# Start of the layer-0 expert slots and length of the opening phase in the fused attention-and-experts stage

A Trainium2 kernel in raw Bass, reviewed for correctness before it was run.

## The reference

~~~python
import numpy as np
import jax
import jax.numpy as jnp
def _softmax(x, axis=-1):
    return jax.nn.softmax(x, axis=axis)
def _gelu(x):
    return jax.nn.gelu(x, approximate=True)
def _silu(x):
    return jax.nn.silu(x)
def _sigmoid(x):
    return jax.nn.sigmoid(x)
def _layernorm(x, axis=-1, eps=1e-05):
    m = jnp.mean(x, axis=axis, keepdims=True)
    v = jnp.var(x, axis=axis, keepdims=True)
    return (x - m) / jnp.sqrt(v + eps)
def _scatter_add(tgt, idx, src, axis=0):
    return tgt.at[idx].add(src)
def _segment_sum(src, seg, n):
    return jax.ops.segment_sum(src, seg, n)
kernel_name = 'mk_adj_ffn_d2_adj_r2_a1138b'
def setup_inputs(seed: int=0):
    np.random.seed(seed)
    _w = jnp.asarray
    def _rec_inputs():
        import jax
        import jax.numpy as jnp
        _gk = jax.random.key(seed)
        x = -0.0002928 + 1 * jax.random.normal(jax.random.fold_in(_gk, 1), (128, 64, 128), jnp.float32)
        _a = jax.random.bernoulli(jax.random.fold_in(_gk, 2), 0.125, (128, 64, 64))
        _a = jnp.logical_or(_a, jnp.swapaxes(_a, -1, -2))
        _a = jnp.logical_or(_a, jnp.eye(64, dtype=bool))
        adj = _a.astype(jnp.int32)
        return (x, adj)
    x, adj = _rec_inputs()
    def _L0_gnn_setup():
        import jax, jax.numpy as jnp
        import numpy as np
        NEG_BIG = -9000000000000000.0
        key = jax.random.key(seed)
        k1, k2, k3, k4 = jax.random.split(key, 4)
        B, N, FIN, FOUT = (8, 1024, 128, 128)
        inp = jax.random.normal(k1, (B, N, FIN), dtype=jnp.float32)
        adj = jax.random.randint(k2, (B, N, N), 0, 2, dtype=jnp.int32)
        W = jax.random.normal(k3, (FIN, FOUT), dtype=jnp.float32) * (1.414 / np.sqrt(FIN))
        a = jax.random.normal(k4, (2 * FOUT, 1), dtype=jnp.float32) * 0.1
        return {'input': inp, 'adj': adj, 'W': W, 'a': a}
    _L0_gnn_all = _L0_gnn_setup()
    _L0_gnn_in = {k: v for k, v in _L0_gnn_all.items() if k in ('W', 'a')}
    del _L0_gnn_all
    def _L0_ffn_setup():
        import jax, jax.numpy as jnp
        import numpy as np
        B, S, D, H, E, K = (8, 4096, 128, 512, 8, 2)
        key = jax.random.key(seed)
        ks = jax.random.split(key, 7)
        s_in = 1.0 / np.sqrt(D)
        s_hid = 1.0 / np.sqrt(H)
        return {'x': jax.random.normal(ks[0], (B, S, D), dtype=jnp.float32), 'Wg': jax.random.uniform(ks[1], (E, D), jnp.float32, -s_in, s_in), 'bg': jax.random.uniform(ks[2], (E,), jnp.float32, -s_in, s_in), 'W1': jax.random.uniform(ks[3], (E, H, D), jnp.float32, -s_in, s_in), 'b1': jax.random.uniform(ks[4], (E, H), jnp.float32, -s_in, s_in), 'W2': jax.random.uniform(ks[5], (E, D, H), jnp.float32, -s_hid, s_hid), 'b2': jax.random.uniform(ks[6], (E, D), jnp.float32, -s_hid, s_hid)}
    _L0_ffn_all = _L0_ffn_setup()
    _L0_ffn_in = {k: v for k, v in _L0_ffn_all.items() if k in ('Wg', 'bg', 'W1', 'b1', 'W2', 'b2')}
    del _L0_ffn_all
    def _L1_gnn_setup():
        import jax, jax.numpy as jnp
        import numpy as np
        OUT = 128
        NUM_LAYERS = 3
        def _gru_cell(inp, h, w_ih, w_hh, b_ih, b_hh):
            gi = inp @ w_ih.T + b_ih
            gh = h @ w_hh.T + b_hh
            i_r, i_z, i_n = jnp.split(gi, 3, axis=-1)
            h_r, h_z, h_n = jnp.split(gh, 3, axis=-1)
            r = jax.nn.sigmoid(i_r + h_r)
            z = jax.nn.sigmoid(i_z + h_z)
            n = jnp.tanh(i_n + r * h_n)
            return (1.0 - z) * n + z * h
        key = jax.random.key(seed)
        ks = jax.random.split(key, 8)
        B, N, D = (32, 256, 128)
        x = jax.random.normal(ks[0], (B, N, D), dtype=jnp.float32)
        adj = jax.random.randint(ks[1], (B, N, N), 0, 2, dtype=jnp.int32)
        s = 1.0 / np.sqrt(OUT)
        weight = jax.random.uniform(ks[2], (NUM_LAYERS, OUT, OUT), jnp.float32, -s, s)
        w_ih = jax.random.uniform(ks[3], (3 * OUT, OUT), jnp.float32, -s, s)
        w_hh = jax.random.uniform(ks[4], (3 * OUT, OUT), jnp.float32, -s, s)
        b_ih = jax.random.uniform(ks[5], (3 * OUT,), jnp.float32, -s, s)
        b_hh = jax.random.uniform(ks[6], (3 * OUT,), jnp.float32, -s, s)
        return {'x': x, 'adj': adj, 'weight': weight, 'w_ih': w_ih, 'w_hh': w_hh, 'b_ih': b_ih, 'b_hh': b_hh}
    _L1_gnn_all = _L1_gnn_setup()
    _L1_gnn_in = {k: v for k, v in _L1_gnn_all.items() if k in ('weight', 'w_ih', 'w_hh', 'b_ih', 'b_hh')}
    del _L1_gnn_all
    def _L1_ffn_setup():
        import jax, jax.numpy as jnp
        import numpy as np
        D_MODEL = 128
        N_EXPERTS = 16
        HIDDEN = 256
        SCALE = 0.02
        key = jax.random.key(seed)
        ks = jax.random.split(key, 5)
        x = jax.random.normal(ks[0], (4, 4096, D_MODEL), dtype=jnp.float32)
        gate_w = jax.random.normal(ks[1], (D_MODEL, N_EXPERTS), dtype=jnp.float32) * SCALE
        gate_b = jnp.zeros((N_EXPERTS,), dtype=jnp.float32)
        w1 = jax.random.normal(ks[2], (N_EXPERTS, D_MODEL, HIDDEN), dtype=jnp.float32) * SCALE
        w2 = jax.random.normal(ks[3], (N_EXPERTS, D_MODEL, HIDDEN), dtype=jnp.float32) * SCALE
        w3 = jax.random.normal(ks[4], (N_EXPERTS, HIDDEN, D_MODEL), dtype=jnp.float32) * SCALE
        return {'x': x, 'gate_w': gate_w, 'gate_b': gate_b, 'w1': w1, 'w2': w2, 'w3': w3}
    _L1_ffn_all = _L1_ffn_setup()
    _L1_ffn_in = {k: v for k, v in _L1_ffn_all.items() if k in ('gate_w', 'gate_b', 'w1', 'w2', 'w3')}
    del _L1_ffn_all
    return {'x': x, 'adj': adj, 'L0_gnn_W': _L0_gnn_in['W'], 'L0_gnn_a': _L0_gnn_in['a'], 'L0_ffn_Wg': _L0_ffn_in['Wg'], 'L0_ffn_bg': _L0_ffn_in['bg'], 'L0_ffn_W1': _L0_ffn_in['W1'], 'L0_ffn_b1': _L0_ffn_in['b1'], 'L0_ffn_W2': _L0_ffn_in['W2'], 'L0_ffn_b2': _L0_ffn_in['b2'], 'L1_gnn_weight': _L1_gnn_in['weight'], 'L1_gnn_w_ih': _L1_gnn_in['w_ih'], 'L1_gnn_w_hh': _L1_gnn_in['w_hh'], 'L1_gnn_b_ih': _L1_gnn_in['b_ih'], 'L1_gnn_b_hh': _L1_gnn_in['b_hh'], 'L1_ffn_gate_w': _L1_ffn_in['gate_w'], 'L1_ffn_gate_b': _L1_ffn_in['gate_b'], 'L1_ffn_w1': _L1_ffn_in['w1'], 'L1_ffn_w2': _L1_ffn_in['w2'], 'L1_ffn_w3': _L1_ffn_in['w3']}
def reference(x, adj, L0_gnn_W, L0_gnn_a, L0_ffn_Wg, L0_ffn_bg, L0_ffn_W1, L0_ffn_b1, L0_ffn_W2, L0_ffn_b2, L1_gnn_weight, L1_gnn_w_ih, L1_gnn_w_hh, L1_gnn_b_ih, L1_gnn_b_hh, L1_ffn_gate_w, L1_ffn_gate_b, L1_ffn_w1, L1_ffn_w2, L1_ffn_w3):
    import jax
    import jax.numpy as jnp
    def _L0_gnn_ref(input, adj, W, a):
        import jax, jax.numpy as jnp
        import numpy as np
        NEG_BIG = -9000000000000000.0
        alpha = 0.2
        h = jnp.matmul(input, W)
        F = h.shape[-1]
        a1, a2 = (a[:F, 0], a[F:, 0])
        s1 = jnp.einsum('bnf,f->bn', h, a1)
        s2 = jnp.einsum('bnf,f->bn', h, a2)
        e = s1[:, :, None] + s2[:, None, :]
        e = jax.nn.leaky_relu(e, negative_slope=alpha)
        e = jnp.where(adj > 0, e, NEG_BIG)
        attention = jax.nn.softmax(e, axis=2)
        h_prime = jnp.matmul(attention, h)
        return jax.nn.elu(h_prime)
    def _L0_ffn_ref(x, Wg, bg, W1, b1, W2, b2):
        import jax, jax.numpy as jnp
        import numpy as np
        B, S, D, H, E, K = (8, 4096, 128, 512, 8, 2)
        gate_scores = jnp.einsum('bsd,ed->bse', x, Wg) + bg
        topk_scores, topk_idx = jax.lax.top_k(gate_scores, K)
        topk_probs = jax.nn.softmax(topk_scores, axis=-1)
        combine = jnp.sum(topk_probs[..., None] * jax.nn.one_hot(topk_idx, E, dtype=x.dtype), axis=-2)
        out = jnp.zeros_like(x)
        for e in range(E):
            h = jax.nn.relu(jnp.einsum('bsd,hd->bsh', x, W1[e]) + b1[e])
            y = jnp.einsum('bsh,dh->bsd', h, W2[e]) + b2[e]
            out = out + combine[..., e:e + 1] * y
        return out
    def _L1_gnn_ref(x, adj, weight, w_ih, w_hh, b_ih, b_hh):
        import jax, jax.numpy as jnp
        import numpy as np
        OUT = 128
        NUM_LAYERS = 3
        def _gru_cell(inp, h, w_ih, w_hh, b_ih, b_hh):
            gi = inp @ w_ih.T + b_ih
            gh = h @ w_hh.T + b_hh
            i_r, i_z, i_n = jnp.split(gi, 3, axis=-1)
            h_r, h_z, h_n = jnp.split(gh, 3, axis=-1)
            r = jax.nn.sigmoid(i_r + h_r)
            z = jax.nn.sigmoid(i_z + h_z)
            n = jnp.tanh(i_n + r * h_n)
            return (1.0 - z) * n + z * h
        A = (adj != 0).astype(x.dtype)
        h = x
        L = weight.shape[0]
        for i in range(L):
            m = jnp.einsum('bnd,de->bne', h, weight[i])
            aggr = jnp.einsum('bst,bsd->btd', A, m)
            h = _gru_cell(aggr, h, w_ih, w_hh, b_ih, b_hh)
        return h
    def _L1_ffn_ref(x, gate_w, gate_b, w1, w2, w3):
        import jax, jax.numpy as jnp
        import numpy as np
        D_MODEL = 128
        N_EXPERTS = 16
        HIDDEN = 256
        SCALE = 0.02
        n_experts = w1.shape[0]
        logits = jnp.einsum('bsd,de->bse', x, gate_w) + gate_b
        probs = jax.nn.softmax(logits, axis=-1)
        top_probs, top_idx = jax.lax.top_k(probs, 2)
        top_probs = top_probs / jnp.sum(top_probs, axis=-1, keepdims=True)
        dispatch = jnp.sum(jax.nn.one_hot(top_idx, n_experts, dtype=x.dtype) * top_probs[..., None], axis=-2)
        h1 = jnp.einsum('bsd,edh->bseh', x, w1)
        h2 = jnp.einsum('bsd,edh->bseh', x, w2)
        hidden = jax.nn.silu(h1) * h2
        expert_out = jnp.einsum('bseh,eho->bseo', hidden, w3)
        return jnp.einsum('bseo,bse->bso', expert_out, dispatch)
    x = x + _L0_gnn_ref(_layernorm(x, axis=-1), adj, L0_gnn_W, L0_gnn_a)
    x = x + _L0_ffn_ref(_layernorm(x, axis=-1), L0_ffn_Wg, L0_ffn_bg, L0_ffn_W1, L0_ffn_b1, L0_ffn_W2, L0_ffn_b2)
    x = x + _L1_gnn_ref(_layernorm(x, axis=-1), adj, L1_gnn_weight, L1_gnn_w_ih, L1_gnn_w_hh, L1_gnn_b_ih, L1_gnn_b_hh)
    x = x + _L1_ffn_ref(_layernorm(x, axis=-1), L1_ffn_gate_w, L1_ffn_gate_b, L1_ffn_w1, L1_ffn_w2, L1_ffn_w3)
    return x
_drawn_inputs = setup_inputs
def setup_inputs(seed=0):
    import zlib
    import numpy as np
    out = dict(_drawn_inputs(seed))
    spreads = {'L1_ffn_gate_b': (0.0, 0.8)}
    factors = {'L0_ffn_b1': 2.709,
     'L1_ffn_gate_w': 8.0,
     'L1_ffn_w1': 8.0,
     'L1_ffn_w2': 8.0,
     'L1_ffn_w3': 8.0}
    for name, (base, spread) in spreads.items():
        noise = np.random.default_rng([zlib.crc32(name.encode()), seed]).standard_normal(out[name].shape)
        drawn = base * np.exp(spread * noise) if base else spread * noise
        out[name] = jnp.asarray(drawn.astype(out[name].dtype))
    for name, factor in factors.items():
        out[name] = (out[name] * factor).astype(out[name].dtype)
    return out
~~~

## The kernel before

This version passed the check below.

Parts that the change does not touch are left out, as marked.

~~~python
import concourse.bass as bass
from concourse import mybir
from contextlib import ExitStack
F32 = mybir.dt.float32
BF16 = mybir.dt.bfloat16
I32 = mybir.dt.int32
U32 = mybir.dt.uint32
ALU = mybir.AluOpType
ACT = mybir.ActivationFunctionType
AX = mybir.AxisListType
P = 128
GRAPHS, N, D = 128, 64, 128
TOKENS = GRAPHS * N
NT = TOKENS // P
G = 4
NG = NT // G
GN = G * P
PAIR = 2
UNROLL = 8
TURN = 4
PACK, BITS = 4, 4
LEAD = 2
SPREAD = 4
KNOWN = 80
HELD = 4
FLIGHTS = 2 * UNROLL
DOUBLE = 2 * P
FOUR = 4
DOUBLES = 56
SINGLES = 24
FIRST_SLOT = 21
EARLY = 5
OUT_BUFFERS = 8
NEG = -float(1 << 55)
EPS = 1e-5
E0, H0 = 8, 512
E1, H1 = 16, 256
TOPK = 2
LAYERS = 3
REGION = TOKENS + P
ROW = D + 1
class Steps:
    def __init__(self, sem, names):
        self.sem, self.names = sem, names.split()
    def upto(self, name, s):
        return s * len(self.names) + (self.names.index(name) + 1)
def wait(eng, steps, name, s):
    if type(s) is int and s < 0:
        return
    eng.wait_ge(steps.sem, steps.upto(name, s))
def alone(eng, c):
    eng.nop(nofuse=True)
def behind(at, n):
    return type(at.s) is not int or at.s >= n
class At:
    def __init__(self, i, j):
        self.i, self.j = i, j
        self.s = 2 * i + j if type(i) is int else (i * 2 + j if j >= 0 else i * 2 - (-j))
        self.b = j % 2
        k = j // 2
        self.half = i + k if type(i) is int or k >= 0 else i - (-k)
    def back(self, n):
        return self.s - n
def prev(at):
    return At(at.i, at.j - 1)
def tiles_of(experts):
    most = (TOKENS * TOPK - experts) // P + experts
    return -(-most // 8) * 8
def words_of(experts):
    return tiles_of(experts) // PACK
def program(nc, x, adj, gat_w, gat_wT, gat_a2, gate0_w, gate0_b, w1, b1, w2, b2,
            gnn_wT, w_ihT, w_hhT, b_ih, b_hh, gate1_w, gate1_b, w12, w3, out):
    with ExitStack() as ctx:
        def sb(name, shape, dt=F32):
            return ctx.enter_context(nc.sbuf_tensor(name, shape, dt))
        c = Shared()
        c.semaphore = lambda name: ctx.enter_context(nc.semaphore(name))
        c.queue0 = nc.dram_tensor("queue0", (E0 * (REGION + P), ROW), F32, kind="Internal").ap()
        c.queue1 = nc.dram_tensor("queue1", (E1 * (REGION + P), ROW), F32, kind="Internal").ap()
        c.result0 = nc.dram_tensor("result0", (TOPK * TOKENS + 2 * E0 * P, D), F32, kind="Internal").ap()
        c.result1 = nc.dram_tensor("result1", (TOPK * TOKENS + 2 * E1 * P, D), F32, kind="Internal").ap()
        c.x = sb("x_res", [P, NT, D])
        c.ident = sb("ident", [P, P])
        c.before = sb("before", [P, P], BF16)
        c.ones = sb("ones", [P, P], BF16)
        c.iota_e = sb("iota_e", [P, E1 + 1])
        c.region = sb("region", [P, E1 + 1])
        c.carry = sb("carry", [P, E1])
        c.ids = sb("ids", [P, TOPK, NT], I32)
        c.prob = sb("prob", [P, TOPK, NT])
        c.half_neg = sb("half_neg", [P, G])
        c.pad = sb("pad", [P, 2 * E1, ROW])
        c.iota_j = sb("iota_j", [P, PACK])
        c.digit = sb("digit", [P, PACK])
        c.tile_row = sb("tile_row", [1, tiles_of(E1)], I32)
        c.tile_words = sb("tile_words", [1, LEAD + words_of(E1) + PACK], I32)
        c.carry_i = sb("carry_i", [1, E1], I32)
        c.gnn_w = sb("gnn_w", [D, LAYERS * D])
        c.w_ih = sb("w_ih_sb", [D, 3 * D])
        c.w_hh = sb("w_hh_sb", [D, 3 * D])
        c.w_agg = sb("w_agg", [D, LAYERS, 3 * D])
        c.b_ih = sb("b_ih_sb", [D, 3])
        c.b_hh = sb("b_hh_sb", [D, 3])
        c.gate1_w = sb("gate1_w_sb", [D, E1])
        c.gate1_b = sb("gate1_b_sb", [P, E1])
        c.filled = ctx.enter_context(nc.semaphore("filled"))
        c.half_made = ctx.enter_context(nc.semaphore("half_made"))
        c.pad_made = ctx.enter_context(nc.semaphore("pad_made"))
        c.constants_made = ctx.enter_context(nc.semaphore("constants_made"))
        c.landed = [[ctx.enter_context(nc.semaphore(f"landed{b}_{q}")) for q in range(SPREAD)] for b in range(TURN)]
        c.landed_before = [[0] * SPREAD for b in range(TURN)]
        c.sent = [ctx.enter_context(nc.semaphore(f"sent{k}")) for k in range(UNROLL)]
        c.sent_before = [0] * UNROLL
        c.sent_first = [ctx.enter_context(nc.semaphore(f"sent_first{k}")) for k in range(UNROLL)]
        c.iota_single = sb("iota_single", [P, SINGLES])
        c.step_double = sb("step_double", [P, FOUR])
        c.step_single = sb("step_single", [P, SINGLES])
        c.rows = [sb(f"rows{q}", [P, TOPK, G, ROW]) for q in range(TURN)]
        c.slots = [sb(f"slots{q}", [P, TOPK, G], U32) for q in range(TURN)]
        c.xq = [sb(f"xq{k}", [P, PAIR, ROW]) for k in range(HELD)]
        c.arrived = [ctx.enter_context(nc.semaphore(f"e1_arrived{k}")) for k in range(HELD)]
        c.gap = sb("gap", [P, NT])
        c.edges = [sb(f"edges{b}", [P, G, P]) for b in range(2)]
        c.den = sb("den", [P, NT])
        c.prob_step = ctx.enter_context(nc.semaphore("prob_step"))
        table1 = table_buffers(nc, ctx, "t1_", E1)
        c.y = [sb(f"g_y{b}", [P, G, TOPK, D]) for b in range(2)]
        c.adj = [sb(f"g_adj{b}", [P, G, N], I32) for b in range(2)]
        c.group_arrived = [ctx.enter_context(nc.semaphore(f"group_arrived{b}")) for b in range(2)]
        with ExitStack() as stage:
            up = stage.enter_context(nc.sbuf_tensor("w1_sb", [D, E0 * H0], F32))
            down = stage.enter_context(nc.sbuf_tensor("w2_sb", [P, E0 * H0], F32))
            up_b = stage.enter_context(nc.sbuf_tensor("b1_sb", [P, E0 * H0 // P], F32))
            down_b = stage.enter_context(nc.sbuf_tensor("b2_sb", [P, E0 * D], F32))
            weights, small_weights = ((up, w1), (down, w2)), (
                (up_b[:], b1), (down_b[:], b2.partition_broadcast(P)), (c.gnn_w[:], gnn_wT), (c.w_ih[:], w_ihT),
                (c.w_hh[:], w_hhT), (c.b_ih[:], b_ih), (c.b_hh[:], b_hh), (c.gate1_w[:], gate1_w),
                (c.gate1_b[:], gate1_b.partition_broadcast(P)))
            gat_and_experts(nc, c, x, adj, gat_w, gat_wT, gat_a2, gate0_w, gate0_b, weights, small_weights, up_b, down_b)
            groups_landed(c)
        with ExitStack() as stage:
            up = stage.enter_context(nc.sbuf_tensor("w12_sb", [D, E1 * 2 * H1], F32))
            down = stage.enter_context(nc.sbuf_tensor("w3_sb", [P, E1 * H1], F32))
            gru_and_routing(nc, c, adj, ((up, w12), (down, w3)), table1)
            groups_landed(c)
            y = [g for g in c.y]
            for q in range(TURN):
                flat = c.rows[q][:].rearrange("p k t r -> p (k t r)")
                y.append(flat[:, 0:G * TOPK * D].rearrange("p (t k d) -> p t k d", t=G, k=TOPK))
            for b in range(OUT_BUFFERS - len(y)):
                y.append(stage.enter_context(nc.sbuf_tensor(f"o_y{b}", [P, G, TOPK, D], F32)))
            finish = Finish(nc, ctx, c, out, y)
            experts(nc, c, 1, c.queue1, c.result1, E1, H1 // P, up, down, None, None, table1, (NG - 2, NG - 1), None,
                    finish)
class Shared:
    pass
def make_constants(pool, c):
    pool.memset(c.half_neg[:], -0.5).then_inc(c.half_made, 1)
    pool.memset(c.ident[:], 0.0).then_inc(c.filled, 1)
    pool.memset(c.before[:], 1.0).then_inc(c.filled, 1)
    pool.memset(c.ones[:], 1.0)
    for q in range(PACK):
        pool.memset(c.digit[:, q:q + 1], float(1 << (BITS * q)))
    pool.memset(c.tile_words[:], 0)
    pool.iota(c.iota_e[:], pattern=[[1, E1 + 1]], base=0, channel_multiplier=0,
              allow_small_or_imprecise_dtypes=True)
    pool.iota(c.region[:], pattern=[[REGION, E1 + 1]], base=0, channel_multiplier=0,
              allow_small_or_imprecise_dtypes=True)
    pool.iota(c.iota_single[:], pattern=[[1, SINGLES]], base=0, channel_multiplier=0,
              allow_small_or_imprecise_dtypes=True)
    pool.iota(c.step_double[:], pattern=[[DOUBLE, FOUR]], base=0, channel_multiplier=0,
              allow_small_or_imprecise_dtypes=True)
    pool.iota(c.step_single[:], pattern=[[P, SINGLES]], base=0, channel_multiplier=0,
              allow_small_or_imprecise_dtypes=True)
    pool.iota(c.iota_j[:], pattern=[[1, PACK]], base=0, channel_multiplier=PACK,
              allow_small_or_imprecise_dtypes=True)
    for k in range(TOPK):
# ... lines 178 to 332 left out
def table_buffers(nc, ctx, prefix, experts_n):
    def sb(name, shape, dt=F32):
        return ctx.enter_context(nc.sbuf_tensor(prefix + name, shape, dt))
    def sem(name):
        return ctx.enter_context(nc.semaphore(prefix + name))
# ... lines 338 to 473 left out
class TokenTables:
    def __init__(self, nc, ctx, c, experts_n):
        def sb(name, shape, dt=F32):
            return ctx.enter_context(nc.sbuf_tensor("tt_" + name, shape, dt))
        def sem(name):
            return c.semaphore("tt_" + name)
# ... lines 480 to 522 left out
    def doubles_2(self, v, c):
# ... lines 524 to 534 left out
        v.drain()
    def doubles_3(self, v, c, batch):
        n = self.n
        passed, weighed, row = self.passed[:, 0:FOUR, :], self.weighed[:, 0:FOUR, 0:n - 1], self.row[:, 0:FOUR]
        at = slice(batch * FOUR, (batch + 1) * FOUR)
        v.tensor_tensor(self.delta[:, 0:n - 1], self.base[:, 1:n], self.base[:, 0:n - 1], ALU.subtract)
        v.tensor_reduce(self.expert[:, 0:FOUR], passed, AX.X, ALU.add)
# ... lines 542 to 547 left out
        with self.exact():
            v.tensor_reduce(self.words[:, batch:batch + 1], self.expert[:, 0:FOUR], AX.X, ALU.add)
        v.drain()
        v.scalar_tensor_tensor(out=self.rows[:, at], in0=row, scalar=self.base[:, 0:1], in1=c.step_double[0:1, :],
# ... lines 552 to 614 left out
def gat_and_experts(nc, c, x, adj, gat_w, gat_wT, gat_a2, gate_w, gate_b, weights, small_weights, up_b, down_b):
    with ExitStack() as ctx:
        def sb(name, shape, dt=F32):
            return ctx.enter_context(nc.sbuf_tensor("a_" + name, shape, dt))
        def pb(name, shape, dt=F32):
            return ctx.enter_context(nc.psum_tensor("a_" + name, shape, dt))
        def sem(name):
            return c.semaphore("a_" + name)
# ... lines 623 to 629 left out
        pairs = DOUBLES + SINGLES // PAIR
        turns = -(-(pairs + 2 + FIRST_SLOT) // FOUR)
        tables = TokenTables(nc, ctx, c, E0)
        tables.exact = lambda: nc.allow_low_precision(reason="whole numbers, below two to the twentieth")
# ... lines 634 to 675 left out
        def scores_at(s):
            return ps_y[:, 0:G * E0] if s + 2 < EARLY else ps_o[:, 0, 0:G * E0]
        def ranks_at(s):
            return ps_y[:, G * E0:G * E0 + (G + 1) * E0] if s + 2 < EARLY else ps_o[:, 1, 0:(G + 1) * E0]
        half_o = ps_o[:, :, 0:2 * (D + 1)].rearrange("p b (j d) -> p b j d", j=2)
        def halves(ap):
# ... lines 682 to 694 left out
        VM = Steps(sem("v_mask"), "neg")
        VA = Steps(sem("v_attend"), "lrelu max centred")
        VU = Steps(sem("v_update"), "rinv z xz x1")
        VS = Steps(sem("v_scores"), "scores ids top where hot both")
        VK = Steps(sem("v_ranks"), "ranked carried pick slots")
        AN1, AN2 = (Steps(sem(f"a_norm{k}"), "log rstd normed") for k in (1, 2))
        AH, AE = Steps(sem("a_h"), "h"), Steps(sem("a_scores"), "e")
        AA, AZ, AC = Steps(sem("a_attend"), "exp"), Steps(sem("a_elu"), "elu"), Steps(sem("a_rows"), "rows")
        QX, QA = Steps(sem("q_project"), "s h"), Steps(sem("q_attend"), "mixed")
        QR, QK = Steps(sem("q_route"), "scored"), Steps(sem("q_ranks"), "ranked")
# ... lines 705 to 713 left out
        def stages(T, j):
            p = FOUR * T + j - FIRST_SLOT
            return slot_of(p), slot_of(p - 1), slot_of(p - 2)
        block = ctx.enter_context(nc.Block(no_gpsimd_drain=True))
        @block.sync
        def _(sp):
# ... lines 720 to 741 left out
            for p in range(pairs):
                slot = Slot(p)
                if slot.double and p % FOUR == 0:
                    batch = p // FOUR
                    sp.wait_ge(tables.made, batch + 1)
                    for s in range(0 if batch == 0 else batch + 2, batch + 3):
                        wait_landed(sp, c, s % TURN, s // TURN + 1)
                    starts = values(tables.rows, p, FOUR, E0 * REGION - DOUBLE)
# ... lines 750 to 804 left out
        def _(v):
# ... lines 806 to 826 left out
            def aggregate(m, V, s):
                wait(v, V, "stats", s)
                alone(v, c)
                for t in range(G):
                    last = v.bn_aggr(m.mv[:, t, :], m.stats[:, t, :])
                last.then_inc(V.sem, 1)
            def shift(m, V, A, s):
                wait(v, A, "rstd", s)
                v.scalar_tensor_tensor(out=m.shift[:], in0=m.mv[:, :, 0], scalar=-1.0, in1=m.rstd[:],
                                       op0=ALU.mult, op1=ALU.mult).then_inc(V.sem, 1)
            def stats_1(s):
                v.wait_ge(arrived[s % TURN], 32 * (s // TURN + 1))
                alone(v, c)
                stats(norm1, VN1, s)
            def mask(s):
                wait(v, QX, "s", s - 2)
                v.tensor_scalar(neg[s % 2][:], adj_sb[:, s * G:(s + 1) * G, :], 0.0, NEG, ALU.is_le,
                                ALU.mult).then_inc(VM.sem, 1)
            def attend(s):
                wait(v, AE, "e", s)
                v.scalar_tensor_tensor(out=e[:], in0=e[:], scalar=0.2, in1=e[:], op0=ALU.mult,
                                       op1=ALU.max).then_inc(VA.sem, 1)
                wait(v, VA, "lrelu", s)
                v.tensor_reduce(rowmax[:], e[:], AX.X, ALU.max).then_inc(VA.sem, 1)
                wait(v, VA, "max", s)
                v.tensor_tensor(e[:], e[:], bc(rowmax[:], N), ALU.subtract).then_inc(VA.sem, 1)
            def mixed(s):
                wait(v, QA, "mixed", s)
                v.reciprocal(halves(rinv[:].unsqueeze(2)), half_o[:, :, :, D:D + 1]).then_inc(VU.sem, 1)
                wait(v, VU, "rinv", s)
                wait(v, AZ, "elu", s - 1)
                v.tensor_tensor(halves(z[:]), half_o[:, :, :, 0:D], halves(bc(rinv[:], D)), ALU.mult).then_inc(VU.sem, 1)
            def update(s):
                xs = c.x[:, s * G:(s + 1) * G, :]
                wait(v, VU, "z", s)
                v.scalar_tensor_tensor(out=xz[:], in0=z[:], scalar=-1.0, in1=xs, op0=ALU.max, op1=ALU.add).then_inc(VU.sem, 1)
                wait(v, VU, "xz", s)
                wait(v, AZ, "elu", s)
                v.scalar_tensor_tensor(out=xs, in0=elu[:], scalar=1.0, in1=xz[:], op0=ALU.min, op1=ALU.add).then_inc(VU.sem, 1)
            def route(s):
                wait(v, QR, "scored", s)
                v.tensor_tensor(score[:], scores_at(s).rearrange("p (t e) -> p t e", t=G),
                                gb_sb[:, None, :].to_broadcast([P, G, E0]), ALU.add).then_inc(VS.sem, 1)
                v.tensor_copy(rows[s % TURN][:, :, :, D:ROW].bitcast(I32),
                              c.ids[:, :, s * G:(s + 1) * G].unsqueeze(3)).then_inc(VS.sem, 1)
                wait(v, VS, "scores", s)
                alone(v, c)
                for t in range(G):
                    last = v.max(top[:, t, :], score[:, t, :])
                last.then_inc(VS.sem, 1)
                wait(v, VS, "top", s)
                alone(v, c)
                for t in range(G):
                    last = v.max_index(where[:, t, :], top[:, t, :], score[:, t, :])
                last.then_inc(VS.sem, 1)
                v.tensor_tensor(c.gap[:, s * G:(s + 1) * G], top[:, :, 1], top[:, :, 0], ALU.subtract)
                wait(v, VS, "where", s)
                v.tensor_tensor(hot[:], c.iota_e[:, None, None, 0:E0].to_broadcast([P, TOPK, G, E0]),
                                bc(where[:, :, 0:TOPK].rearrange("p t k -> p k t"), E0), ALU.is_equal).then_inc(VS.sem, 1)
                wait(v, VS, "hot", s)
                v.tensor_tensor(both[:, 0:G, :], hot[:, 0, :, :], hot[:, 1, :, :], ALU.add).then_inc(VS.sem, 1)
            def place(s):
                carry, ranks_ps = c.carry[:, 0:E0], ranks_at(s)
                wait(v, QK, "ranked", s)
                wait(v, VK, "carried", s - 1)
                v.tensor_tensor(rank[:], ranks_ps[:, 0:G * E0].rearrange("p (t e) -> p t e", t=G),
                                carry[:, None, :].to_broadcast([P, G, E0]), ALU.add).then_inc(VK.sem, 1)
                wait(v, VK, "ranked", s)
                v.tensor_tensor(carry, ranks_ps[:, G * E0:(G + 1) * E0], carry, ALU.add).then_inc(VK.sem, 1)
                v.tensor_tensor(pick[:], hot[:], rank[:, None, :, :].to_broadcast([P, TOPK, G, E0]),
                                ALU.mult).then_inc(VK.sem, 1)
                wait(v, VK, "pick", s)
                with nc.allow_low_precision(reason="one term of each sum is not zero, a whole number"):
                    v.tensor_reduce(slots[s % TURN][:], pick[:], AX.X, ALU.add).then_inc(VK.sem, 1)
            def begin(slot):
                v.wait_ge(x_turned, slot.p + 1)
                if slot.p >= UNROLL:
                    for t in range(PAIR):
                        v.wait_ge(sent[t][slot.k], before[t][slot.k] + 16 * (slot.p // UNROLL))
                v.tensor_copy(ids[slot.k][:], xq[slot.p % HELD][:, :, D:ROW]).then_inc(ids_copied, 1)
                if slot.p >= 2:
                    v.wait_ge(h_made, 2 * (slot.p - 1))
                for t in range(1 if slot.double else PAIR):
                    last = v.tensor_copy(up_of[slot.b][:, t * wide:(t + 1) * wide],
                                         up[:, bass.ds(expert_of(slot, t) * wide, wide)])
                last.then_inc(up_copied, 1)
            def relu(slot):
                v.wait_ge(h_made, 2 * slot.p + 2)
                if slot.p >= 2:
                    v.wait_ge(y_made, slot.p - 1)
                if slot.double:
                    for q in range(2):
                        last = v.tensor_scalar(hT[slot.b][:, (2 + q) * DOUBLE:(3 + q) * DOUBLE],
                                               ps_up[1][:, q * DOUBLE:(q + 1) * DOUBLE],
                                               up_b[:, bass.ds(expert_of(slot, 0) * chunks + 2 + q, 1)], 0.0, ALU.add,
                                               ALU.max)
                    last.then_inc(hT_vec, 1)
                else:
                    for q in range(chunks):
                        last = v.tensor_scalar(hT[slot.b][:, wide + q * P:wide + (q + 1) * P], ps_up[1][:, q * P:(q + 1) * P],
                                               up_b[:, bass.ds(expert_of(slot, 1) * chunks + q, 1)], 0.0, ALU.add, ALU.max)
                    last.then_inc(hT_vec, 1)
            def add_bias(slot):
                v.wait_ge(y_made, slot.p + 1)
                pairs_y = ps_y.rearrange("p (t d) -> p t d", t=PAIR)
                if slot.double:
                    v.tensor_tensor(y[slot.k][:], pairs_y, down_b[:, bass.ds(expert_of(slot, 0) * D, D)][:, None, :]
                                    .to_broadcast([P, PAIR, D]), ALU.add).then_inc(y_copied, 1)
                else:
                    for t in range(PAIR):
                        last = v.tensor_tensor(y[slot.k][:, t, :], pairs_y[:, t, :],
                                               down_b[:, bass.ds(expert_of(slot, t) * D, D)], ALU.add)
                    last.then_inc(y_copied, 1)
            def rest(at_up, at_down):
                if at_up:
                    relu(at_up)
                if at_down:
                    add_bias(at_down)
            stats_1(0)
            aggregate(norm1, VN1, 0)
            copy_products()
            mask(0)
            shift(norm1, VN1, AN1, 0)
            for T in range(turns):
                g, before_g, two_back, next_g = group(T), group(T - 1), group(T - 2), group(T + 1)
                batch = T - 4
                if T < EARLY:
                    stats_1(next_g)
                    aggregate(norm1, VN1, next_g)
                    if before_g is not None:
                        update(before_g)
                    shift(norm1, VN1, AN1, next_g)
                    if before_g is not None:
                        wait(v, VU, "x1", before_g)
                        stats(norm2, VN2, before_g)
                        aggregate(norm2, VN2, before_g)
                    mask(next_g)
                    attend(g)
                    if before_g is not None:
                        shift(norm2, VN2, AN2, before_g)
                    if two_back is not None:
                        route(two_back)
                    mixed(g)
                    if two_back is not None:
                        place(two_back)
                    if batch == 0:
                        wait(v, VK, "carried", batch + 2)
                        tables.doubles_1(v, c)
                        tables.doubles_2(v, c)
                        tables.doubles_3(v, c, batch)
                    continue
                now, at_up, at_down = stages(T, 0)
                if two_back is not None:
                    route(two_back)
                if now:
                    begin(now)
                rest(at_up, at_down)
                if before_g is not None:
                    update(before_g)
                if T == NG + 2:
                    tables.singles_1(v, c)
                now, at_up, at_down = stages(T, 1)
                if g is not None:
                    attend(g)
                if now:
                    begin(now)
                if two_back is not None:
                    place(two_back)
                rest(at_up, at_down)
                if before_g is not None:
                    stats(norm2, VN2, before_g)
                    aggregate(norm2, VN2, before_g)
                if 0 <= batch < tables.batches:
                    wait(v, VK, "carried", batch + 2)
                    tables.doubles_1(v, c)
                if T == NG + 2:
                    tables.singles_2(v, c)
                now, at_up, at_down = stages(T, 2)
                if before_g is not None:
                    shift(norm2, VN2, AN2, before_g)
                if now:
                    begin(now)
                if next_g is not None:
                    stats_1(next_g)
                    aggregate(norm1, VN1, next_g)
                rest(at_up, at_down)
                if next_g is not None:
                    mask(next_g)
                if T == NG + 2:
                    tables.singles_3(v, c)
                if 0 <= batch < tables.batches:
                    tables.doubles_2(v, c)
                now, at_up, at_down = stages(T, 3)
                if next_g is not None:
                    shift(norm1, VN1, AN1, next_g)
                if g is not None:
                    mixed(g)
                if now:
                    begin(now)
                if 0 <= batch < tables.batches:
                    tables.doubles_3(v, c, batch)
                rest(at_up, at_down)
                if T == NG + 2:
                    tables.real_tiles(v, c)
                    v.wait_ge(c.prob_step, 1)
                    v.tensor_scalar(c.den[:], c.gap[:], 1.0, None, ALU.add)
                    v.drain()
                    v.reciprocal(c.prob[:, 0, :], c.den[:])
                    v.drain()
                    v.tensor_tensor(c.prob[:, 1, :], c.gap[:], c.prob[:, 0, :], ALU.mult)
        @block.scalar
        def _(act):
            expert_of = TileExperts(nc, act, tables)
            act.wait_ge(c.half_made, 1)
            act.preload_act_table_set("natural_log_exp_and_others")
            act.activation(act_warm[:], c.half_neg[:, 0:1], ACT.Exp)
            act.wait_ge(fixed, 1)
            def inverse_std(m, V, A, s):
                wait(act, V, "agg", s)
                act.activation(m.log[:], m.mv[:, :, 1], ACT.Ln, bias=eps[:]).then_inc(A.sem, 1)
                wait(act, A, "log", s)
                act.activation(m.rstd[:], m.log[:], ACT.Exp, scale=-0.5).then_inc(A.sem, 1)
            def normalise_to(dst, m, s):
                for t in range(G):
                    last = act.activation(dst[:, t, 0:D], c.x[:, s * G + t, :], ACT.Identity,
                                          bias=m.shift[:, t:t + 1], scale=m.rstd[:, t:t + 1])
                return last
            def normalise_1(s):
                wait(act, VN1, "shift", s)
                if s:
                    act.wait_ge(turned, turn_of["x", s - 1] + 1)
                alone(act, c)
                normalise_to(xn, norm1, s).then_inc(AN1.sem, 1)
            def normalise_2(s):
                wait(act, VN2, "shift", s)
                if s >= TURN:
                    wait_landed(act, c, s % TURN, s // TURN)
                alone(act, c)
                normalise_to(rows[s % TURN][:, 0, :, :], norm2, s).then_inc(AN2.sem, 1)
            def copy_turned(kind, s, dst):
                act.wait_ge(turned, turn_of[kind, s] + 1)
                act.activation(dst[:], ps_t[:], ACT.Copy).then_inc(turned_out, 1)
            def copy_rows(s):
                wait(act, AN2, "normed", s)
                act.activation(rows[s % TURN][:, 1, :, 0:D], rows[s % TURN][:, 0, :, 0:D], ACT.Copy).then_inc(AC.sem, 1)
            def copy_e(s):
                wait(act, QX, "s", s)
                act.activation(e[:], ps_s[:, 0:G * N].rearrange("p (t n) -> p t n", t=G), ACT.Copy).then_inc(AE.sem, 1)
            def copy_h(s):
                wait(act, QX, "h", s)
                wait(act, QA, "mixed", s - 2)
                act.activation(h[s % 2][:, :, 0:D], ps_h.rearrange("p (t d) -> p t d", t=G), ACT.Copy,
                               bias=-1.0).then_inc(AH.sem, 1)
            def exps(s):
                wait(act, VA, "centred", s)
                if s:
                    act.wait_ge(turned, turn_of["p", s - 1] + 1)
                alone(act, c)
                for q in range(2):
                    cells = slice(q * N, (q + 1) * N)
                    last = act.activation(pbd[cells, :, q * N:(q + 1) * N], e[cells, :, :], ACT.Exp)
                last.then_inc(AA.sem, 1)
            def elus(s):
                wait(act, VU, "z", s)
                wait(act, VU, "x1", s - 1)
                act.activation(elu[:], z[:], ACT.Exp, bias=1.0).then_inc(AZ.sem, 1)
            def turn_out(slot):
                act.wait_ge(x_turned, slot.p + 1)
                if slot.p >= 2:
                    act.wait_ge(h_made, 2 * (slot.p - 1))
                act.activation(xT[slot.b][:], ps_x, ACT.Copy).then_inc(xT_copied, 1)
            def relu(slot):
                act.wait_ge(h_made, 2 * slot.p + 1)
                if slot.p >= 2:
                    act.wait_ge(y_made, slot.p - 1)
                size, n = (DOUBLE, 2) if slot.double else (P, chunks)
                for q in range(n):
                    last = act.activation(hT[slot.b][:, q * size:(q + 1) * size], ps_up[0][:, q * size:(q + 1) * size],
                                          ACT.Relu, bias=up_b[:, bass.ds(expert_of(slot, 0) * chunks + q, 1)])
                last.then_inc(hT_act, 1)
            inverse_std(norm1, VN1, AN1, 0)
            normalise_1(0)
            for T in range(turns):
                g, before_g, next_g = group(T), group(T - 1), group(T + 1)
                if T < EARLY:
                    copy_turned("x", g, xnT)
                    inverse_std(norm1, VN1, AN1, next_g)
                    normalise_1(next_g)
                    if before_g is not None:
                        inverse_std(norm2, VN2, AN2, before_g)
                    copy_e(g)
# ... lines 1118 to 1177 left out
        def _(pe):
# ... lines 1179 to 1188 left out
            def score_rows(s):
                pe.wait_ge(turned_out, turn_of["r", s] + 1)
                if s + 2 < EARLY:
                    wait(pe, VK, "carried", s - 1)
                else:
# ... lines 1194 to 1199 left out
            def project(s):
# ... lines 1201 to 1212 left out
                wait(pe, VU, "z", s - 1)
                if s >= EARLY:
                    wait(pe, VS, "scores", s - 2)
                for t in range(G):
# ... lines 1217 to 1229 left out
            def mix(s):
                pe.wait_ge(turned_out, turn_of["p", s] + 1)
                wait(pe, AH, "h", s)
                if s >= EARLY:
                    wait(pe, VK, "carried", s - 2)
                for t in range(G):
# ... lines 1236 to 1277 left out
            for T in range(turns):
                g, before_g, two_back = group(T), group(T - 1), group(T - 2)
                if T < EARLY:
                    wait(pe, AN1, "normed", g)
                    turn_in("x", g, xn)
# ... lines 1283 to 1329 left out
def gru_and_routing(nc, c, adj, weights, table):
    pairs, layers = NG // 2, LAYERS
    with ExitStack() as ctx:
        def sb(name, shape, dt=F32):
            return ctx.enter_context(nc.sbuf_tensor("g_" + name, shape, dt))
        def pb(name, shape, dt=F32):
            return ctx.enter_context(nc.psum_tensor("g_" + name, shape, dt))
        def sem(name):
            return c.semaphore("g_" + name)
# ... lines 1339 to 1365 left out
        VR = Steps(sem("v_run"), "reset cand diff scaled state")
        VH = Steps(sem("v_head"), "add0 x2")
        VN = Steps(sem("v_head_norm"), "stats agg vare")
        VE = Steps(sem("v_edges"), "edges")
        QH, AH, GH = Steps(sem("q_head"), "turned"), Steps(sem("a_head"), "state"), Steps(sem("g_head"), "rstd shift")
        AN = Steps(sem("a_head_norm"), "normed")
        VT = Steps(sem("v_tail"), "x3 stats agg vare ids")
        VS = Steps(sem("v_scores"), "scores top where wheref hot0 hot1 both")
        VK = Steps(sem("v_ranks"), "ranked carried slot0 slot1 slots gap")
# ... lines 1375 to 1377 left out
        GT = Steps(sem("g_tail"), "rstd shift")
# ... lines 1379 to 1744 left out
def experts(nc, c, layer, queue, result, experts_n, chunks, up, down, up_b, down_b, table, late, next_adj, finish):
# ... lines 1746 to 1749 left out
    with ExitStack() as ctx:
        def sb(name, shape, dt=F32):
            return ctx.enter_context(nc.sbuf_tensor(f"e{layer}_" + name, shape, dt))
        def pb(name, shape, dt=F32):
            return ctx.enter_context(nc.psum_tensor(f"e{layer}_" + name, shape, dt))
        def sem(name):
            return c.semaphore(f"e{layer}_" + name)
# ... lines 1757 to 1998 left out
class Finish:
    def __init__(self, nc, ctx, c, out, y):
        def sem(name):
            return ctx.enter_context(nc.semaphore("o_" + name))
# ... lines 2003 to 2070 left out
def kernel(**inputs):
# ... lines 2072 to 2076 left out
    args = [nc.dram_tensor(k, a.shape, mybir.dt.from_np(a.dtype), kind="ExternalInput").ap()
            for k, a in arrays.items()]
    args.append(nc.dram_tensor("out", (TOKENS, D), F32, kind="ExternalOutput").ap())
# ... lines 2080 to 2083 left out
~~~

## The change

The first stage runs graph attention group by group and feeds expert tile pairs into the same turns as soon as their rows have been queued. The change starts the first expert slot three steps later and runs one more turn of the opening, attention-only schedule, so slot 0 falls on the first step of turn 6. Because turn 5 is now an opening turn, the opening branch on the Vector engine builds the tile table of every batch that falls in it, not only batch 0. Each batch's table and gathers then get more lead before the slots that use them.

~~~diff
--- before.py
+++ after.py
@@ -27,10 +27,10 @@
 DOUBLE = 2 * P
 FOUR = 4
 DOUBLES = 56
 SINGLES = 24
-FIRST_SLOT = 21
-EARLY = 5
+FIRST_SLOT = 24
+EARLY = 6
 OUT_BUFFERS = 8
 NEG = -float(1 << 55)
 EPS = 1e-5
 E0, H0 = 8, 512
@@ -968,9 +968,9 @@
                         route(two_back)
                     mixed(g)
                     if two_back is not None:
                         place(two_back)
-                    if batch == 0:
+                    if batch >= 0:
                         wait(v, VK, "carried", batch + 2)
                         tables.doubles_1(v, c)
                         tables.doubles_2(v, c)
                         tables.doubles_3(v, c, batch)
~~~

## The check

The check is the build for the chip, then a run in the instruction-level simulator with its race detector on. The run must end, and the outputs must be finite and agree with the reference within bounds. The ways it can end:

A. it passes
B. a data race: two accesses to the same memory (SBUF, PSUM or DRAM) that nothing orders, a PSUM bank conflict among them
C. a semaphore race: a wait that different increments can meet, or an increment or clear that is not ordered with a wait and can change what the wait sees
D. deadlock or hang: instructions wait on each other for ever, whether the build finds the cycle, the simulator stops, or the run times out
E. NaN or inf turns up in an output or on the way
F. wrong values: finite, but they differ from the reference by more than the check allows
G. a read of memory that was never written or still holds another tile's data, or an access out of bounds
H. the build refuses the kernel: no space, an operand or instruction that the hardware rules do not allow, or a check of the builder such as low-precision accumulation
I. the chip stops the program with an error

## The review, before the run

**Slot arithmetic.** `p = FOUR * T + j - FIRST_SLOT`.
- Turn 5 gives p = -4..-1, so no opening turn owes a slot. Slot 0 begins at T=6, j=0.
- `pairs` is 56 + 12 = 68. `turns` becomes ceil(94/4) = 24.
- The last `at_down` (p-2 = 67) needs step 93, which is T=23, j=1, inside the range. The surplus steps rely on `slot_of` giving nothing past 67, as the old version did with p up to 70.

**Tables.** `batch = T - 4`, so the opening branch now meets batches 0 (T=4) and 1 (T=5).
- With the old `batch == 0`, batch 1 would be skipped and `sp.wait_ge(tables.made, batch + 1)` would run one short. `batch >= 0` closes that.
- T=6..17 make batches 2..13, so 14 batches cover 56 doubles, each once and in order.
- `wait(v, VK, "carried", batch + 2)` at T=5 names group 3, which is that turn's `two_back`. `place(two_back)` comes just before it.
- Running `doubles_1/2/3` back to back already happened at T=4. Outputs go to separate columns (`rows[:, at]`, `words[:, batch:batch+1]`), so a further lead overwrites nothing still to be read.

**Lead.** Batch b is ready at the end of turn 4+b. Its first slot was at step 4b+21 and is now at 4b+24 (T=6+b). Group b+2, which the gather waits to see landed, is placed at T=4+b. Singles are made at T=18; slot 56 moves from T=19, j=1 to T=20, j=0.

**PSUM `ps_y`.** Scores and ranks of groups with `s + 2 < EARLY`, now s = 0..3, live there.
- The last read is `place(3)` at T=5. The first expert write is slot 0's down product at T=6, j=2.
- PE needs the hidden values of V's `relu(0)` (T=6, j=1). V issues that after the explicit wait on `carried` 3 in batch 1. Ordered.

**PSUM `ps_o`.** From group 4 the scores and ranks use it, at T=6.
- `project` and `mix` add their waits on group s-2 from `s >= EARLY`, so s=6 waits for group 4, the first one there.
- `score_rows` flips on the same `s + 2 < EARLY`. All the tests move together. The Trainium skill's PSUM page makes two engines in one bank and quadrant an error, so this agreement matters.

**Row buffers.** Opening turn 5 runs `normalise_2(4)`, the first reuse of `rows[0]` inside the opening. Its `if s >= TURN: wait_landed(...)` waits for group 0, whose slots were placed at T=2. No slot is involved, so there is no cycle. V's later `ids` copy follows through the `scored` chain.

**Landed semaphores.** Group b+6 reuses the semaphores of group b+2 and is placed at T=b+8. Sync's wait for b+2 precedes gather 4b, which `begin(4b)` at T=b+6 needs. Increments for different groups stay apart.

**Expert buffers.** `xq`, `ids`, `xT`, `hT`, `y` and the sent counts go by p, not T or j. The shift changes no count. Slots now align with j=0, but every j already carried a slot in the old steady state.

**Values and shapes.** Tile choice, tables, gathers and arithmetic are unchanged; no new operand or allocation appears. Early turn 5 does the same set of group steps as late turn 5 would, in the opening order.

**Least trust.** The unseen part of the Sync and GpSimd streams. If loads of x were tied to the end of a batch's four gathers, slot 4b+3's gather now waits for slot 4b-1 at T=5+b, j=3, instead of T=5+b, j=0. A load with minimal lead, needed by `stats_1(next_g)` at j=2 of that turn, would then close a cycle. A load at the head of the batch still follows `made` at T=4+b, as before. The order of PE transposes (`turn_of`) is also unseen, but both branches appear to use x, p, r.

A 85%, B 4%, C 2%, D 6%, E 0.5%, F 1%, G 1%, H 0.5%, I 0%.
Forecast: A

## The result

The version passed the check. It also gave the right result on a Trainium2 chip.

## An earlier try

An earlier version of this change read memory that it had not written, or went out of bounds:

~~~text
RuntimeError: Attempt to read data for sbuf tensor tt_rows (id: 93) accessed memory that's uninitialized
~~~

From that version to this one:

~~~diff
--- before.py
+++ after.py
@@ -963,19 +963,19 @@
                     mask(next_g)
                     attend(g)
                     if before_g is not None:
                         shift(norm2, VN2, AN2, before_g)
                     if two_back is not None:
                         route(two_back)
                     mixed(g)
                     if two_back is not None:
                         place(two_back)
-                    if batch == 0:
+                    if batch >= 0:
                         wait(v, VK, "carried", batch + 2)
                         tables.doubles_1(v, c)
                         tables.doubles_2(v, c)
                         tables.doubles_3(v, c, batch)
                     continue
                 now, at_up, at_down = stages(T, 0)
                 if two_back is not None:
                     route(two_back)
                 if now:
~~~

## Which parts matter

Each of these was run through the same check:

- the change without its part at lines 31 to 32 (from `FIRST_SLOT = 21`) of the kernel before: passed the check
- the change without its part at lines 972 to 972 (from `if batch == 0:`) of the kernel before: read memory that it had not written, or went out of bounds ("RuntimeError: Attempt to read data for sbuf tensor tt_rows (id: 93) accessed memory that's uninitialized")

## Why

The change holds because three things move together: the turn at which the full schedule starts, the step at which slot 0 starts, and the branch that builds a tile table for each batch.

**Slots.** `p = FOUR * T + j - FIRST_SLOT` with 24 gives p = -4 to -1 in turn 5 and p = 0 at T=6, j=0. The opening branch ends in `continue` and never calls `begin` or `rest` on the Vector engine, so no slot may fall in it. With `EARLY = 6` and the old 21, slot 0 would sit at T=5, j=1, in a turn that issues no Vector slot work. That combination was not run.

**Tables.** `batch = T - 4`, so the opening turns now meet batch 0 at T=4 and batch 1 at T=5. Under `if batch >= 0:` both are built, and T=6 to 17 build batches 2 to 13 in the later branch. That makes 14 batches of four for the 56 doubles. Batch 1 fills columns 4 to 7 through `at = slice(batch * FOUR, (batch + 1) * FOUR)`.

The earlier try decides this place. It had the new constants but kept `if batch == 0:`, so nothing built batch 1. It stopped with "Attempt to read data for sbuf tensor tt_rows (id: 93) accessed memory that's uninitialized". The likely path follows from `sp.wait_ge(tables.made, batch + 1)`, which counts builds and does not name one. Batch 2, built at T=6, would be the second build and would release the wait meant for batch 1. `values(tables.rows, p, FOUR, ...)` would then read columns 4 to 7, which nobody wrote. This supposes one increment of `made` per build; that line is not printed.

The change without its constants passed. With `EARLY = 5` the opening turns give batch at most 0, so `>= 0` and `== 0` choose the same single turn. The new condition does nothing alone and is required once turn 5 becomes an opening turn. Dropping the condition altogether would build for negative batches as well; not run.

**Inputs of batch 1.** `wait(v, VK, "carried", batch + 2)` at T=5 names group 3. `place(two_back)` for that group stands just above it in the same turn, so the carry is current and the wait can be met.

**`ps_y`.** `s + 2 < EARLY` now keeps the scores and ranks of groups 0 to 3 there. The last reads belong to `place(3)` at T=5. `relu` of slot 0 comes at T=6, j=1, after the wait on `carried` of group 3, and also after `place(4)`, which waits on the same step through `wait(v, VK, "carried", s - 1)`. The down product that reuses the bank would need that `relu`, though its Tensor engine lines are left out.

**`ps_o`.** Group 4 is the first to put scores and ranks there. The added waits of `project` and `mix` start at `s >= EARLY`, so group 6 waits for group 4. All these tests read the one constant, so they switch together; a literal 5 in one of them would have let placement and waits disagree (not run).

**Not settled.** The two constants were never tried separately. The Sync and GpSimd streams are mostly left out, so their order rests on the pass and not on a reading. Nothing shown says whether the change makes the kernel faster.

## On a chip

The result states that this version also gave the right result on a Trainium2 chip, so the values held under real timing in what was run there. A right result does not prove that every order is enforced. How many chip runs were made, and how long they took, is not shown.

## The review in hindsight

The forecast was right. The deciding step was the count of batches against opening turns: `batch = T - 4` meets 0 and 1, and "`batch >= 0` closes that". The earlier try confirms that this was the weak place, because the old condition failed there.

One detail was left unfinished. The review said that with the old condition the wait on `tables.made` "would run one short". If each build raises the count once, that is true, and the last wait, for 14 builds, could not be met; but it does not say what happens before that. A counted wait does not know which batch raised it, so the build of batch 2 would pass for the build of batch 1. The run shows that an uninitialised read of `tt_rows` came first. The slice `at` in `doubles_3` next to the count in the Sync wait would have shown this.

The stated doubt about the order of loads on other streams came to nothing; most of those lines are left out.

## What to carry to other kernels

When a constant moves the border between an opening schedule and a steady one, list what the steady branch did in every turn that changes sides, and check that the opening branch now does it or that the work has moved to another turn, as the slots did here. A condition such as `== 0` may be correct only because one turn used to qualify. A wait on a count of builds does not prove that the right build was made: if one is skipped, the next can satisfy the wait and the reader may find memory that was never written.
